# A change to a kernel

A Trainium2 kernel in raw Bass. Each change is traced through the code before it is run; then its result is given, and at the end why.

## The inputs

From the reference program:

~~~python
kernel_name = 'mk_recurrent_d1_jaxref_r4_a6d66e'
_drawn_inputs = setup_inputs
def setup_inputs(seed: int=0):
    np.random.seed(seed)
    _w = jnp.asarray
    def _L0_attn_setup():
        import jax, jax.numpy as jnp
        import numpy as np
        THETA = 10000.0
        def _rope_tables(seq_len, dk, dtype):
            pos = jnp.arange(seq_len, dtype=jnp.float32)[:, None]
            k = jnp.arange(dk // 2, dtype=jnp.float32)[None, :]
            angle = pos / THETA ** (2.0 * k / dk)
            return (jnp.sin(angle).astype(dtype), jnp.cos(angle).astype(dtype))
        def _apply_rope(t, sin, cos):
            even = t[..., 0::2]
            odd = t[..., 1::2]
            even_out = even * cos - odd * sin
            odd_out = even * sin + odd * cos
            out = jnp.stack([even_out, odd_out], axis=-1)
            return out.reshape(t.shape)
        key = jax.random.key(seed)
        ks = jax.random.split(key, 5)
        b, s, d = (2, 512, 256)
        std = np.sqrt(2.0 / (d + d))
        return {'x': jax.random.normal(ks[0], (b, s, d), dtype=jnp.float32), 'wq': jax.random.normal(ks[1], (d, d), dtype=jnp.float32) * std, 'wk': jax.random.normal(ks[2], (d, d), dtype=jnp.float32) * std, 'wv': jax.random.normal(ks[3], (d, d), dtype=jnp.float32) * std, 'wo': jax.random.normal(ks[4], (d, d), dtype=jnp.float32) * std}
    _L0_attn_in = _L0_attn_setup()
    def _L0_ffn_setup():
        import jax, jax.numpy as jnp
        import numpy as np
        DIM = 256
        HIDDEN = 768
        SCALE = 1.0 / 127.0
        def _dequant(w_int, dtype):
            return w_int.astype(dtype) * jnp.asarray(SCALE, dtype)
        key = jax.random.key(seed)
        k_x, k_g, k_u, k_d = jax.random.split(key, 4)
        x = jax.random.normal(k_x, (4, 512, DIM), dtype=jnp.float32)
        w_gate = jax.random.randint(k_g, (HIDDEN, DIM), -127, 128, dtype=jnp.int32)
        w_up = jax.random.randint(k_u, (HIDDEN, DIM), -127, 128, dtype=jnp.int32)
        w_down = jax.random.randint(k_d, (DIM, HIDDEN), -127, 128, dtype=jnp.int32)
        return {'x': x, 'w_gate': w_gate, 'w_up': w_up, 'w_down': w_down}
    _L0_ffn_in = _L0_ffn_setup()
    _d = {'L0_attn_x': _L0_attn_in['x'], 'L0_attn_wq': _L0_attn_in['wq'], 'L0_attn_wk': _L0_attn_in['wk'], 'L0_attn_wv': _L0_attn_in['wv'], 'L0_attn_wo': _L0_attn_in['wo'], 'L0_ffn_w_gate': _L0_ffn_in['w_gate'], 'L0_ffn_w_up': _L0_ffn_in['w_up'], 'L0_ffn_w_down': _L0_ffn_in['w_down']}
    _x0 = _d['L0_attn_x']
    _d['L0_attn_x'] = jax.random.normal(jax.random.fold_in(jax.random.key(seed), 1), (8, 1024, 256), dtype=_x0.dtype)
    del _x0
    return _d
def setup_inputs(seed=0):
    import zlib
    import numpy as np
    out = dict(_drawn_inputs(seed))
    spreads = {}
    factors = {}
    for name, (base, spread) in spreads.items():
        noise = np.random.default_rng([zlib.crc32(name.encode()), seed]).standard_normal(out[name].shape)
        drawn = base * np.exp(spread * noise) if base else spread * noise
        out[name] = jnp.asarray(drawn.astype(out[name].dtype))
    for name, factor in factors.items():
        out[name] = (out[name] * factor).astype(out[name].dtype)
    return out
~~~

## The kernel

This version passes the check below. Parts that the changes do not touch are left out, as marked.

~~~python
import concourse.bass as bass
from concourse import mybir
from contextlib import ExitStack
import struct
F32 = mybir.dt.float32
F16 = mybir.dt.float16
BF16 = mybir.dt.bfloat16
I32 = mybir.dt.int32
ACT = mybir.ActivationFunctionType
ALU = mybir.AluOpType
AX = mybir.AxisListType
P = 128
B, S, D = 8, 1024, 256
H, DK = 16, 16
# ... lines 15 to 20 left out
CH = 512
CT = CH // P
HALVES = S // CH
PAIRS = DK // 2
# ... lines 25 to 27 left out
VW = 32
PARTS = 2
STACK = 3 * DK
MAXROWS = 2
ROWS = STACK + MAXROWS
TILE = 64
# ... lines 34 to 43 left out
class Stage:
    def __init__(self, ctx, nc, name, k, per):
        self.sem = ctx.enter_context(nc.semaphore(name))
        self.k, self.per = k, per
        self.lead = per + 2
    def start(self, eng):
        eng.sem_inc(self.sem, self.lead * self.k)
    def after(self, step, count=None):
        loop, off = step
        count = self.k if count is None else count
        return loop * (self.per * self.k) + ((off + self.lead) * self.k + count)
def hold(eng, sem):
    eng.sem_inc(sem, 1)
def earlier(step, n):
    return step[0], step[1] - n
class Chain:
    def __init__(self, eng, sem):
        self.eng, self.sem, self.n = eng, sem, 0
    def __call__(self, instruction):
        instruction.then_inc(self.sem, 1)
        self.n += 1
        self.eng.wait_ge(self.sem, self.n)
def project_phase(nc, ps, keep, x, wq, wk, wv, wo, w_gate, w_up, w_down, cs, scratch):
    q_parts_d, k_parts_d, v_d, gate_d = scratch
    ident, identh, woT, gs, g_st = keep["ident"], keep["identh"], keep["woT"], keep["gs"], keep["g_st"]
    pick, future, exp_table, s_c = keep["pick"], keep["future"], keep["exp_table"], keep["s_c"]
    ctx = ExitStack()
    with ctx:
        sb = lambda n, s, d: ctx.enter_context(nc.sbuf_tensor(n, s, d))
        sem = lambda n: ctx.enter_context(nc.semaphore(n))
        stage = lambda n, k: Stage(ctx, nc, n, k, HALVES)
        wqkT = sb("wqkT", [P, 2, KD, 4, P], F16)
        wvT = sb("wvT", [P, 2, KD, D], F16)
        winv = sb("winv", [P, 4], F32)
        wguT = sb("wguT", [P, 2, MH, KD, P], F16)
# ... lines 79 to 84 stand in the diff
        mv = sb("mv", [P, CT, 2], F32)
        ve = sb("ve", [P, CT], F32)
        rstd = sb("rstd", [P, CT], F32)
        xn = sb("xn", [P, CT, D], F32)
        xh = sb("xh", [P, CT, D], F16)
        xl = sb("xl", [P, CT, D], F16)
        xTh = sb("xTh", [P, HALVES, CT, KD, P], F16)
        xTl = sb("xTl", [P, HALVES, CT, KD, P], F16)
        vs = sb("vs", [P, CT, H, VW], F32)
        s_trig = [sem(f"s_trig{c}") for c in range(HALVES)]
        s_ones = sem("s_ones")
        s_cast = sem("s_cast")
        s_max, s_maxT, s_scale = sem("s_max"), sem("s_maxT"), sem("s_scale")
        s_whi, s_wlo = sem("s_whi"), sem("s_wlo")
        s_held = sem("s_held")
        s_unfilled = sem("s_unfilled")
        s_wload = [sem(f"s_wload{i}") for i in range(4)]
        s_iload = [sem(f"s_iload{i}") for i in range(3)]
        s_ints = [sem(f"s_ints{i}") for i in range(3)]
        s_prep = sem("s_prep")
        s_wt = sem("s_wt")
        x_ld = [stage(f"x_ld{i}", 0) for i in range(2)]
        ln_stat, ln_aggr = stage("ln_stat", 1), stage("ln_aggr", 1)
        ln_ve, ln_rs, ln_xn = stage("ln_ve", 1), stage("ln_rs", 1), stage("ln_xn", 1)
        x_hi, x_lo = stage("x_hi", 1), stage("x_lo", 1)
        t_hi, t_lo = stage("t_hi", 16), stage("t_lo", 16)
        q_pe, k_pe, v_pe = stage("q_pe", 1), stage("k_pe", 1), stage("v_pe", 1)
        rot_mul, rot_add = stage("rot_mul", 2), stage("rot_add", 2)
        part_hi = stage("part_hi", 2)
        part_lo = stage("part_loq", 1), stage("part_lok", 1)
        v_act = stage("v_act", 1)
        gu_pe, silu, hid = stage("gu_pe", MH), stage("silu", MH), stage("hid", MH)
        LOW_POOL = 4
        hid_hi = stage("hid_hi", MH)
        lo_pool, lo_dve = stage("lo_pool", LOW_POOL), stage("lo_dve", MH - LOW_POOL)
# ... lines 120 to 123 left out
        x_v = x.rearrange("b (c a p) d -> b c p a d", c=HALVES, p=P)
        def x_arrived(eng, step):
            b, c = step
            if c >= HALVES:
                b, c = b + 1, c - HALVES
            eng.wait_ge(x_ld[c].sem, b * 16 + 16)
            return c
        def stats(dve, step):
            c = x_arrived(dve, step)
            dve.wait_ge(ln_aggr.sem, ln_aggr.after(earlier(step, 1)))
            for a in range(CT):
                ins = dve.bn_stats(st[:, a], xs[:, c, a])
            ins.then_inc(ln_stat.sem, 1)
            dve.wait_ge(ln_rs.sem, ln_rs.after(earlier(step, 1)))
            dve.wait_ge(ln_xn.sem, ln_xn.after(earlier(step, 1)))
            dve.wait_ge(ln_stat.sem, ln_stat.after(step))
            hold(dve, s_held)
            for a in range(CT):
                ins = dve.bn_aggr(mv[:, a], st[:, a])
            ins.then_inc(ln_aggr.sem, 1)
        def normalise(dve, step):
            c = step[1] % HALVES
# ... lines 146 to 152 left out
        def inverse_root(pool, step):
            pool.wait_ge(ln_xn.sem, ln_xn.after(earlier(step, 1)))
            pool.wait_ge(ln_aggr.sem, ln_aggr.after(step))
            hold(pool, s_held)
# ... lines 157 to 159 left out
        def high_tokens(act, step):
            act.wait_ge(t_hi.sem, t_hi.after(earlier(step, 1)))
            act.wait_ge(ln_xn.sem, ln_xn.after(step))
            act.activation(xh[:, :, :], xn[:, :, :], ACT.Copy).then_inc(x_hi.sem, 1)
# ... lines 164 to 167 left out
        def transpose_tokens(sp, step):
            c = step[1] % HALVES
            for src, dst, ready, done in ((xh, xTh, x_hi, t_hi), (xl, xTl, x_lo, t_lo)):
                sp.wait_ge(ready.sem, ready.after(step))
                hold(sp, s_held)
                sp.dma_start_transpose(dst[:, c].rearrange("p a k t -> p (a k) t"),
                                       src.rearrange("p a d -> p (a d)")[:, :]).then_inc(done.sem, 16)
        tq = [sb(f"rot{i}", [P, 2, 2, CH], F32) for i in range(2)]
        rr = [sb(f"rr{i}", [P, 2, CH], F32) for i in range(2)]
        parts = [[sb(f"parts{i}{j}", [P, PARTS, 2, CH], F16) for j in range(2)] for i in range(2)]
        NH = 4
        sg = sb("sg", [P, NH, CH], F32)
        h32 = sb("h32", [P, NH, CH], F32)
        hh = sb("hh", [P, MH, CH], F16)
        hl = sb("hl", [P, MH, CH], F16)
        raw = tq[1].rearrange("p t e s -> p (t e s)").rearrange("p (w d) -> p w d", d=D)
        rawi = sb("rawi", [P, 3 * MH, D], I32)
        rawh = sb("rawh", [P, 3 * MH, D], F16)
        wmax = sb("wmax", [P, 4], F32)
        wmaxT = sb("wmaxT", [4, 1], F32)
        ones4 = sb("ones4", [4, P], F32)
        diag4 = sb("diag4", [4, 4], F32)
        wbits = sb("wbits", [P, 4], I32)
        wscale = sb("wscale", [P, 4], F32)
        W_BANK = (4, 5, 0, 1)
        MAX_BANK = 7
        SCALED = 6
        def weight_pieces(i):
            if i < 2:
                view = lambda kd, eo: ps[:, W_BANK[i], kd * D:(kd + 1) * D].rearrange("p (h i two) -> p two i h", i=PAIRS, two=2)[:, eo]
                part = lambda hl, kd, eo: wqkT[:, hl, kd, 2 * i + eo, :].rearrange("p (i h) -> p i h", h=H)
                return [(part(0, kd, eo), part(1, kd, eo), view(kd, eo)) for kd in range(KD) for eo in range(2)]
            w = (wvT if i == 2 else woT)
            return [(w[:, 0].rearrange("p k e -> p (k e)"), w[:, 1].rearrange("p k e -> p (k e)"), ps[:, W_BANK[i], :])]
        qk_dst = [d.rearrange("b (r p) s -> b p r s", p=P) for d in (q_parts_d, k_parts_d)]
        gate_v = gate_d.rearrange("b (c a p) d -> b c p a d", c=HALVES, p=P)
        v_v = v_d.rearrange("b (c a) p e -> b c p a e", c=HALVES)
# ... lines 205 to 212 stand in the diff
                    chunk((B - 1, c), c + 1 < HALVES)
            @block.sync
            def _(sp):
                for s in (t_hi, t_lo, qk_st, v_st, g_st):
                    s.start(sp)
                sp.dma_start(xs[:, 0], x_v[0, 0]).then_inc(x_ld[0].sem, 16)
                for i, w in enumerate((wq, wk, wv, wo)):
                    sp.dma_start(raw[:, 2 * i:2 * i + 2, :], w.rearrange("(m p) d -> p m d", p=P)).then_inc(s_wload[i], 16)
                sp.dma_start(xs[:, 1], x_v[0, 1]).then_inc(x_ld[1].sem, 16)
                for i, w in enumerate((w_gate, w_up)):
                    sp.dma_start(rawi[:, MH * i:MH * (i + 1), :], w.rearrange("(m p) d -> p m d", p=P)).then_inc(s_iload[i], 16)
                def load_trig(c):
                    for t in range(2):
                        sp.dma_start(trig[:, t, :, c * CH:(c + 1) * CH], cs[:, t, :, c * CH:(c + 1) * CH]).then_inc(s_trig[c], 16)
                def transpose_ints(i):
                    sp.wait_ge(s_cast, i + 1)
                    dst = wguT[:, i].rearrange("p m k t -> p (m k) t") if i < 2 else wdT.rearrange("p k m t -> p (k m) t")
                    sp.dma_start_transpose(dst[:, :, :], rawh[:, MH * i:MH * (i + 1), :].rearrange("p m d -> p (m d)")).then_inc(s_ints[i], 16)
                transpose_tokens(sp, (0, 0))
                load_trig(0)
                sp.dma_start(rawi[:, 2 * MH:3 * MH, :].rearrange("p (a m) e -> p a (m e)", a=2),
                             w_down.rearrange("(a p) e -> p a e", p=P)).then_inc(s_iload[2], 16)
                transpose_ints(0)
                transpose_ints(1)
                load_trig(1)
# ... lines 238 to 249 stand in the diff
                        sp.wait_ge(gu_pe.sem, gu_pe.after(earlier(step, 1)))
                        transpose_tokens(sp, nxt(step))
                    for i in range(2):
                        sp.wait_ge(part_lo[i].sem, part_lo[i].after(step))
                        sp.dma_start(qk_dst[i][b, :, :, c * CH:(c + 1) * CH],
                                     parts[i][c].rearrange("p a e s -> p (a e) s")[:, :, :]).then_inc(qk_st.sem, 16)
                    sp.wait_ge(v_act.sem, v_act.after(step))
                    sp.dma_start(v_v[b, c], vs.rearrange("p a h v -> p a (h v)")[:, :, :]).then_inc(v_st.sem, 16)
                    sp.wait_ge(gate_act.sem, gate_act.after(step))
                    sp.dma_start(gate_v[b, c], gs[:, c]).then_inc(g_st.sem, 16)
                over_batches(sp, chunk)
                for s in (qk_st, v_st):
                    sp.wait_ge(s.sem, s.after((B - 1, HALVES - 1)))
            def slot_user(step, m):
                return (step, m - NH) if m >= NH else (earlier(step, 1), MH + m - NH)
            def wait_low(eng, step, m):
                if m < LOW_POOL:
                    eng.wait_ge(lo_pool.sem, lo_pool.after(step, m + 1))
                else:
                    eng.wait_ge(lo_dve.sem, lo_dve.after(step, m - LOW_POOL + 1))
            def low_part(eng, step, i):
                eng.wait_ge(rot_add.sem, rot_add.after(step, i + 1))
                eng.wait_ge(part_hi.sem, part_hi.after(step, i + 1))
                eng.tensor_tensor(parts[i][step[1]][:, 1], rr[i][:, :, :], parts[i][step[1]][:, 0],
                                  ALU.subtract).then_inc(part_lo[i].sem, 1)
            def low(eng, step, m):
                if m in (0, LOW_POOL):
                    eng.wait_ge(down_pe.sem, down_pe.after(earlier(step, 1)))
                eng.wait_ge(hid_hi.sem, hid_hi.after(step, m + 1))
                eng.tensor_tensor(hl[:, m], h32[:, m % NH], hh[:, m], ALU.subtract).then_inc((lo_pool if m < LOW_POOL else lo_dve).sem, 1)
            @block.vector
            def _(dve):
                for s in (ln_stat, ln_aggr, ln_xn, rot_mul, hid, part_lo[0], lo_dve):
                    s.start(dve)
                for s in (keep["max_dve"], keep["mx_join"]):
                    s.start(dve)
                for i in range(2):
                    ins = dve.memset(keep["mxp"][i][:, :, :, :], MASKED)
                ins.then_inc(s_unfilled, 1)
                dve.wait_ge(s_unfilled, 1)
                def weight_max(i):
                    dve.wait_ge(s_wload[i], 16)
                    dve.tensor_reduce(wmax[:, i:i + 1], raw[:, 2 * i:2 * i + 2, :].rearrange("p m d -> p (m d)"), axis=AX.X,
                                      op=ALU.max, apply_absolute_value=True).then_inc(s_max, 1)
                def weight_low(i):
                    dve.wait_ge(s_whi, i + 1)
                    for hi, lo, src in weight_pieces(i):
                        ins = dve.scalar_tensor_tensor(out=lo, in0=src, scalar=wscale[:, i:i + 1], in1=hi,
                                                       op0=ALU.mult, op1=ALU.subtract)
                    ins.then_inc(s_wlo, 1)
                stats(dve, (0, 0))
                for i in range(3):
                    weight_max(i)
                normalise(dve, (0, 0))
                weight_max(3)
                ch = Chain(dve, s_scale)
                dve.wait_ge(s_maxT, 1)
                ch(dve.tensor_reduce(wmaxT[:, :], ps[0:4, MAX_BANK, 0:P], axis=AX.X, op=ALU.max))
                dve.wait_ge(s_prep, 2)
                ch(dve.tensor_tensor(diag4[:, :], ident[0:4, 0:4], wmaxT[:, :].to_broadcast([4, 4]), ALU.mult))
                dve.wait_ge(s_maxT, 2)
                ch(dve.tensor_copy(wscale[:, :], ps[:, MAX_BANK, P:P + 4]))
                ch(dve.tensor_scalar(wbits[:, :], wscale[:, :].bitcast(I32), EXP_BITS, None, ALU.bitwise_and))
                ch(dve.tensor_scalar(wbits[:, :], wbits[:, :], float(LEAST << 23), None, ALU.max))
# ... lines 314 to 326 stand in the diff
                    dve.wait_ge(s_trig[c], 32)
                    dve.wait_ge(rot_add.sem, rot_add.after(earlier(step, 1), i + 1))
                    dve.wait_ge(pe_stage.sem, pe_stage.after(step))
                    for t in range(2):
                        ins = dve.tensor_tensor(tq[i][:, t], ps[:, (Q0, K0)[i]:(Q0, K0)[i] + 2, :],
                                                trig[:, t, :, c * CH:(c + 1) * CH], ALU.mult)
                    ins.then_inc(rot_mul.sem, 1)
                def hidden(step, m):
                    before, mb = slot_user(step, m)
                    dve.wait_ge(hid_hi.sem, hid_hi.after(before, mb + 1))
                    wait_low(dve, before, mb)
                    dve.wait_ge(silu.sem, silu.after(step, m + 1))
                    dve.scalar_tensor_tensor(out=h32[:, m % NH], in0=ps[:, FFN[m] + 1, :], scalar=QSCALE * HSCALE,
# ... lines 340 to 353 stand in the diff
                    for m in range(LOW_POOL, MH):
# ... lines 355 to 362 stand in the diff
                for s in (ln_ve, ln_rs, x_lo, rot_add, part_lo[1], lo_pool):
                    s.start(pool)
                prep = Chain(pool, s_prep)
                prep(pool.memset(ident[:, :], 0.0))
# ... lines 367 to 383 stand in the diff
                    ch(pool.memset(future[:, :, :, :], 0.0))
                    for turned, base in ((0, 0), (1, TILE), (1, -TILE)):
                        ch(pool.affine_select(out=pick[:, turned], in_=pick[:, turned], compare_op=ALU.not_equal, fill=1.0,
                                              base=base, pattern=[[-1, P]], channel_multiplier=1))
                    ch(pool.affine_select(out=future[:, 0], in_=future[:, 0], compare_op=ALU.is_ge, fill=MASKED,
                                          base=0, pattern=[[0, 4], [-1, P]], channel_multiplier=1))
                    for lo in (0, TILE):
                        f = future[:, 1, :, lo:lo + TILE]
                        ch(pool.affine_select(out=f, in_=f, compare_op=ALU.is_ge, fill=MASKED,
                                              base=lo - TILE, pattern=[[0, 4], [-1, TILE]], channel_multiplier=1))
                    ch(pool.memset(future[TILE:P, 1, :, TILE:P], MASKED))
                    ch(pool.memset(exp_table[:, :], 0.0))
                def rotated(step, i):
                    pool.wait_ge(part_hi.sem, part_hi.after(earlier(step, 1), i + 1))
                    pool.wait_ge(part_lo[i].sem, part_lo[i].after(earlier(step, 1)))
                    pool.wait_ge(rot_mul.sem, rot_mul.after(step, i + 1))
                    pool.tensor_tensor(rr[i][:, :, :], tq[i][:, :, 0, :], tq[i][:, :, 1, :], ALU.add).then_inc(rot_add.sem, 1)
# ... lines 401 to 420 stand in the diff
                    ins.then_inc(s_whi, 1)
                def cast_ints(i):
                    act.wait_ge(s_iload[i], 16)
                    act.activation(rawh[:, MH * i:MH * (i + 1), :], rawi[:, MH * i:MH * (i + 1), :], ACT.Copy).then_inc(s_cast, 1)
                high_tokens(act, (0, 0))
                act.wait_ge(s_wt, 4)
# ... lines 427 to 437 stand in the diff
                    act.activation(parts[i][step[1]][:, 0], rr[i][:, :, :], ACT.Copy).then_inc(part_hi.sem, 1)
                def values(step):
                    act.wait_ge(s_prep, 7)
                    act.wait_ge(v_st.sem, v_st.after(earlier(step, 1)))
                    act.wait_ge(v_pe.sem, v_pe.after(step))
                    act.activation(vs[:, :, :, 0:DK].rearrange("p a h v -> p (a h) v"),
                                   ps[:, V0:V0 + 2, :].rearrange("p c (h v) -> p (c h) v", v=DK),
                                   ACT.Copy).then_inc(v_act.sem, 1)
                def gate(step, m):
                    before, mb = slot_user(step, m)
                    act.wait_ge(hid.sem, hid.after(before, mb + 1))
                    act.wait_ge(gu_pe.sem, gu_pe.after(step, m + 1))
                    act.activation(sg[:, m % NH], ps[:, FFN[m], :], ACT.Silu, scale=QSCALE).then_inc(silu.sem, 1)
                def high(step, m):
                    if m == 0:
                        act.wait_ge(down_pe.sem, down_pe.after(earlier(step, 1)))
# ... lines 454 to 463 stand in the diff
                    high_part(step, 1)
                    gate(step, 1)
                    high(step, 0)
                    gate(step, 2)
                    gate(step, 3)
                    high(step, 1)
                    high(step, 2)
                    for m in range(4, MH):
                        gate(step, m)
                        high(step, m - 1)
                    high(step, MH - 1)
                    act.wait_ge(g_st.sem, g_st.after(earlier(step, 2)))
                    for j in range(2):
                        act.wait_ge(down_pe.sem, down_pe.after(step, j + 1))
                        act.activation(gs[:, step[1], 2 * j:2 * j + 2].rearrange("p a d -> p (a d)"), ps[:, V0 + j, :],
                                       ACT.Silu, scale=QSCALE / HSCALE).then_inc(gate_act.sem, 1)
                over_batches(act, chunk)
            @block.tensor
            def _(pe):
                for s in (q_pe, k_pe, v_pe, gu_pe, down_pe, keep["max_pe"]):
                    s.start(pe)
                pe.wait_ge(s_prep, 3)
                for i in range(4):
                    pe.wait_ge(s_wload[i], 16)
                    for kd in range(KD):
                        for m in range(KD):
                            o = (kd * KD + m) * P
                            ins = pe.transpose(ps[:, W_BANK[i], o:o + P], raw[:, 2 * i + m, kd * P:(kd + 1) * P], ident[:, :])
                    ins.then_inc(s_wt, 1)
                pe.wait_ge(s_max, 4)
                pe.transpose(ps[0:4, MAX_BANK, 0:P], wmax[:, :], ident[:, :]).then_inc(s_maxT, 1)
# ... lines 495 to 501 stand in the diff
                        else:
                            pe.wait_ge(s_c, 9)
                        queries_by_keys(pe, ps, keep, s_held, (0, 0), u, T0)
                def chunk(step, more):
                    pe.wait_ge(t_hi.sem, t_hi.after(step))
                    pe.wait_ge(t_lo.sem, t_lo.after(step))
                    c = step[1]
                    products = ((xTh, 0), (xTl, 0), (xTh, 1))
                    terms = [(kd, xx, wp) for kd in range(KD) for xx, wp in products]
                    for i, done in enumerate((q_pe, k_pe)):
                        pe.wait_ge(s_wlo, i + 1)
                        pe.wait_ge(hid.sem, hid.after(earlier(step, 1), (MH, MH - 1)[i]))
                        for eo in range(2):
                            for n, (kd, xx, wp) in enumerate(terms):
                                ins = pe.matmul(ps[:, (Q0, K0)[i] + eo, :], wqkT[:, wp, kd, 2 * i + eo, :], xx[:, c, :, kd, :],
                                                start=n == 0, stop=n == len(terms) - 1)
                            if eo == 1:
                                ins.then_inc(done.sem, 1)
                            peek(step, f"{'qk'[i]}{eo}")
                    pe.wait_ge(gate_act.sem, gate_act.after(earlier(step, 1)))
                    pe.wait_ge(s_wlo, 3)
                    for a in range(CT):
                        for n, (kd, xx, wp) in enumerate(terms):
                            ins = pe.matmul(ps[:, V0 + a // 2, (a % 2) * D:(a % 2 + 1) * D], xx[:, c, a, kd, :],
                                            wvT[:, wp, kd, :], start=n == 0, stop=n == len(terms) - 1)
                    ins.then_inc(v_pe.sem, 1)
                    for m in range(MH):
                        if m < 2:
                            pe.wait_ge(rot_mul.sem, rot_mul.after(step, m + 1))
                        elif m == 2:
                            pe.wait_ge(v_act.sem, v_act.after(step))
                        else:
                            pe.wait_ge(hid.sem, hid.after(step, {3: 1, 4: 2, 5: 4}[m]))
                        for gu in range(2):
# ... lines 536 to 569 left out
                over_batches(pe, chunk)
PEEKS = ({"ffn1": 0, "ffn2": 1, "ffn3": 2, "ffn4": 3, "down0": 4, "down2": 5, "down4": 6},
         {"q0": 7, "q1": 8, "k0": 9, "ffn1": 10, "ffn2": 11, "ffn3": 12, "ffn4": 13, "down0": 14, "down2": 15, "down4": 16})
PEEKED = sum(len(p) for p in PEEKS)
# ... lines 574 to 602 left out
def load_stacks(sp, keep, parts_d, step):
# ... lines 604 to 606 left out
    for t in range(2):
        h, r = slice(g * GH + t * PAIR, g * GH + (t + 1) * PAIR), t * TILE
        sp.dma_start(qs[r:r + 2 * DK], q_v[b, 0:2 * DK, h]).then_inc(ld, 16)
        sp.dma_start(qs[r + 2 * DK:r + 3 * DK], q_v[b, 0:DK, h]).then_inc(ld, 16)
        sp.dma_start(ks[r:r + DK], k_v[b, 0:DK, h]).then_inc(ld, 16)
        sp.dma_start(ks[r + DK:r + 3 * DK], k_v[b, 0:2 * DK, h]).then_inc(ld, 16)
# ... lines 613 to 646 left out
def attention_phase(nc, ps, keep, x, scratch, out):
    q_parts_d, k_parts_d, v_d, gate_d = scratch
    ident, identh, woT, escale, oscale = (keep[n] for n in ("ident", "identh", "woT", "escale", "oscale"))
# ... lines 650 to 662 left out
    with ctx:
        sb = lambda n, s, d: ctx.enter_context(nc.sbuf_tensor(n, s, d))
# ... lines 665 to 677 left out
        gt = sb("gt", [P, HALVES, CT, D], F32)
        xt = sb("xt", [P, HALVES, CT, D], F32)
        zt = sb("zt", [P, HALVES, CT, D], F32)
# ... lines 681 to 683 left out
        s_held = sem("s_held2")
# ... lines 685 to 692 left out
        o_ld = [sem(f"o_ld{c}") for c in range(HALVES)]
        t_hi, t_lo, t_tr, t_ev, t_wo, t_out, t_mul, t_add = (Stage(ctx, nc, n, 1, QB) for n in (
            "ta_hi", "ta_lo", "t_tr", "t_ev", "t_wo", "t_out", "t_mul", "t_add"))
        o_st = [Stage(ctx, nc, f"o_st{c}", 16, 1) for c in range(HALVES)]
        O0, M0 = 2 * SLOTS, 2 * SLOTS + 1
        parts_d = q_parts_d, k_parts_d
        halves = lambda d: d.rearrange("b (c a p) d -> b c p a d", c=HALVES, p=P)
# ... lines 700 to 704 left out
        def ahead(step, n):
            b, g = step
            return not isinstance(b, int) or b * NG + g + n < B * NG
# ... lines 708 to 738 left out
        with nc.Block() as block:
            LAST = B - 1, NG - 1
            def over_groups(group, last_group):
                for b in range(B):
# ... lines 743 to 747 left out
            def output_tiles(step):
                b, g = step
                tiles = ((b - 2, QB - 1), (b - 1, 0)) if g == 0 else ((b - 1, 2 * g - 1), (b - 1, 2 * g))
                return [None if isinstance(t[0], int) and t[0] < 0 else t for t in tiles]
            last_tiles = [(B - 2, t) for t in range(2 * (NG - 1) - 1, QB)] + [(B - 1, t) for t in range(CT)]
            end_tiles = [(B - 1, t) for t in range(CT, QB)]
# ... lines 754 to 774 left out
            def _(sp):
# ... lines 776 to 794 left out
                def load_output(b, c):
                    if isinstance(b, int) and b == 0 and c == 0:
                        sp.wait_ge(g_st.sem, g_st.after((B - 1, HALVES - 1)))
# ... lines 798 to 824 left out
                store_output(B - 2, 1)
                load_output(B - 1, 1)
                store_output(B - 1, 0)
# ... lines 828 to 830 left out
                sp.wait_ge(o_st[0].sem, o_st[0].after((B - 1, 0)))
                sp.wait_ge(o_st[1].sem, o_st[1].after((B - 2, 0)))
                sp.wait_ge(s_stored, 16 * len(end_tiles))
            @block.gpsimd
            def _(pool):
                for s in (mx_parts, causal, t_hi, t_lo, t_mul, t_add):
                    s.start(pool)
                def split_max(step):
                    pool.wait_ge(mx_ld.sem, mx_ld.after(earlier(step, 1)))
                    pool.wait_ge(mx_neg.sem, mx_neg.after(step))
                    hold(pool, s_held)
# ... lines 842 to 844 left out
                def mask(step, n):
                    s, hs = EXPU[diag_units[n]]
                    pool.wait_ge(expo.sem, expo.after(step, diag_units[n] + 1))
                    hold(pool, s_held)
                    for at in diagonal(s):
                        blk = probs(step, s).rearrange("p (t j) s -> p t j s", t=2)[:, :, hs[0]:hs[-1] + 1, at:at + P]
                        pool.affine_select(out=blk, in_=blk, compare_op=ALU.is_ge, fill=0.0, base=0,
                                           pattern=[[0, 2], [0, len(hs)], [1, P]], channel_multiplier=-1).then_inc(causal.sem, 1)
# ... lines 853 to 912 left out
            def _(dve):
                for s in (mx_neg, o_rec, o_norm):
                    s.start(dve)
                def normalise(step, c):
# ... lines 917 to 922 left out
                    dve.reciprocal(rec[:, c], o[:, :, DK]).then_inc(o_rec.sem, 1)
                    dve.wait_ge(o_rec.sem, o_rec.after(step, c + 1))
                    dve.tensor_tensor(an[b % 2][:, c * CT:(c + 1) * CT, g * GH * DK:(g + 1) * GH * DK].rearrange("p q (h e) -> p q h e", e=DK),
                                      o[:, :, 0:DK].rearrange("p (q h) e -> p q h e", h=GH),
                                      rec[:, c].rearrange("p (q h) -> p q h", h=GH).unsqueeze(3).to_broadcast([P, CT, GH, DK]),
# ... lines 928 to 1003 left out
            def _(act):
# ... lines 1005 to 1007 left out
                act.activation(exp_table[:, :], exp_table[:, :], ACT.Exp).then_inc(s_held, 1)
# ... lines 1009 to 1022 left out
                def take_output(step, c):
                    act.wait_ge(o_pe.sem, o_pe.after(earlier(step, 1), c + 1))
                    act.wait_ge(pv_pe.sem, pv_pe.after(step, HALF_STEPS if c == 0 else NSTEP))
                    act.activation(ot[:, c], ps[:, O0, :], ACT.Copy).then_inc(o_act.sem, 1)
                def take_tile(tile, bank):
                    act.wait_ge(t_wo.sem, t_wo.after(earlier(tile, TILES)))
                    act.wait_ge(t_tr.sem, t_tr.after(tile))
                    act.activation(aT[:, tile[1] % TILES], ps[:, bank, 0:D].bitcast(F16).rearrange("p (l k t) -> p l k t", l=2, k=KD),
                                   ACT.Copy).then_inc(t_ev.sem, 1)
                def take_product(tile, bank):
                    act.wait_ge(t_mul.sem, t_mul.after(earlier(tile, TILES)))
                    act.wait_ge(t_wo.sem, t_wo.after(tile))
                    act.activation(ws[:, tile[1] % TILES], ps[:, bank, D:2 * D], ACT.Copy, scale=out_scale).then_inc(t_out.sem, 1)
# ... lines 1036 to 1061 left out
            def _(pe):
# ... lines 1063 to 1065 left out
                def keys_by_queries(step, u):
# ... lines 1067 to 1077 left out
                    hold(pe, s_held)
# ... lines 1079 to 1118 left out
                def transpose_tile(tile, bank):
                    pe.wait_ge(t_lo.sem, t_lo.after(tile))
                    for lo in range(2):
                        for kd in range(KD):
                            o = (lo * KD + kd) * P
                            ins = pe.transpose(ps[:, bank, 0:D].bitcast(F16)[:, o:o + P],
                                               ah[:, tile[1] % TILES, lo, kd * P:(kd + 1) * P], identh[:, :])
# ... lines 1126 to 1133 left out
                for n, (ms, u) in enumerate(first_maxima):
# ... lines 1135 to 1138 left out
                    queries_by_keys(pe, ps, keep, s_held, ms, u, slot_of(n - len(first_maxima)))
                    if (ms, u) == ((0, 0), NM - 1):
                        transpose_max((0, 0))
                def group(step, prev):
                    todo = maxima_of(step)
                    tiles = output_tiles(step)
                    for n in range(TURNS):
                        if ORDER[n] == "E":
                            keys_by_queries(step, E_TURN.index(n))
                        if ORDER[n] == "M" and M_TURN.index(n) < len(todo):
                            wait_slot(pe, step, n)
                            queries_by_keys(pe, ps, keep, s_held, *todo[M_TURN.index(n)], slot_of(n))
# ... lines 1151 to 1206 left out
def program(nc, x, wq, wk, wv, wo, w_gate, w_up, w_down, cs, out):
    nc.disable_value_cache = True
    q_parts_d = nc.dram_tensor("q_parts_d", [B, PARTS * 2 * P, S], F16).ap()
    k_parts_d = nc.dram_tensor("k_parts_d", [B, PARTS * 2 * P, S], F16).ap()
    v_d = nc.dram_tensor("v_d", [B, QB, P, H * VW], F32).ap()
    gate_d = nc.dram_tensor("gate_d", [B, S, D], F32).ap()
    with ExitStack() as ctx:
        ps = ctx.enter_context(nc.psum_tensor("ps", [P, 8, 512], F32))
        keep = {"ident": ctx.enter_context(nc.sbuf_tensor("ident", [P, P], F32)),
                "identh": ctx.enter_context(nc.sbuf_tensor("identh", [P, P], F16)),
                "woT": ctx.enter_context(nc.sbuf_tensor("woT", [P, 2, KD, D], F16)),
                "oscale": ctx.enter_context(nc.sbuf_tensor("oscale", [P, 1], F32)),
                "pick": ctx.enter_context(nc.sbuf_tensor("pick", [P, 2, P], BF16)),
                "future": ctx.enter_context(nc.sbuf_tensor("future", [P, 2, 4, P], BF16)),
                "exp_table": ctx.enter_context(nc.sbuf_tensor("exp_table", [1, 1], F32)),
                "s_c": ctx.enter_context(nc.semaphore("s_c")),
                "escale": ctx.enter_context(nc.sbuf_tensor("escale", [P, 1], F32)),
                "gs": ctx.enter_context(nc.sbuf_tensor("gs", [P, HALVES, CT, D], F32)),
                "qs": [ctx.enter_context(nc.sbuf_tensor(f"qs{g}", [P, PAIR, S], F16)) for g in range(NG)],
                "ks": [ctx.enter_context(nc.sbuf_tensor(f"ks{g}", [P, PAIR, S], F16)) for g in range(NG)],
                "mxp": [ctx.enter_context(nc.sbuf_tensor(f"mxp{i}", [P, GH, QB, SLOTS_Q], F32)) for i in range(2)],
# ... lines 1228 to 1230 left out
                "qk_ld": [ctx.enter_context(nc.semaphore(f"qk_ld{g}")) for g in range(NG)],
                "g_st": Stage(ctx, nc, "g_st", 16, HALVES)}
# ... lines 1233 to 1235 left out
def kernel(**inputs):
# ... lines 1237 to 1247 left out
    angle = _np.arange(S, dtype=f)[:, None] / f(10000.0) ** (f(2.0) * _np.arange(PAIRS, dtype=f)[None, :] / f(DK))
# ... lines 1249 to 1252 left out
    args.append(nc.dram_tensor("out_dram", (B, S, D), F32, kind="ExternalOutput").ap())
# ... lines 1254 to 1256 left out
~~~

## The check

Each version is built for the chip and then run in the instruction-level simulator with its race detector on. The run must end, and the outputs must be finite and agree with the reference within bounds. A version can fail by a data race, a semaphore race, a deadlock, NaN or inf, wrong values, a read of memory that it has not written, or a refusal by the build. The simulator fills memory that was never written with NaN and refuses most reads of bytes that still belong to an earlier tile. The race detector takes semaphore waits and drains, with what follows from them, as order. Queue order serves between TensorE's matmuls and transposes, except in the row-tile case below; on another engine it does not order a compute instruction's write after an earlier compute instruction's read, whatever the distance. It also counts as data races, when nothing orders them, two engines on one PSUM bank and 32-partition quadrant, reads included; two matmuls from different row tiles of one tiling mode into one bank and quadrant; and two Pool instructions in which different Q7 cores both read or both write the same 16 partitions, the cores being counted from each operand's start partition. A wait on an engine's compute instruction covers its earlier compute instructions. Most reads of SBUF or PSUM bytes last written under another tensor's name are refused, padding included.

## Change 1, to the kernel above

~~~diff
--- before.py
+++ after.py
@@ -79,6 +79,7 @@
         wdT = sb("wdT", [P, KD, MH, P], F16)
         trig = sb("trig", [P, 2, 2, S], F32)
         table = sb("table1", [1, 1], F32)
+        warm = sb("warm", [1, 2], F32)
         negh = sb("negh", [P, CT], F32)
         xs = sb("xs", [P, 2, CT, D], F32)
         st = sb("st", [P, CT, 6], F32)
@@ -205,8 +206,14 @@
         with nc.Block() as block:
             def nxt(step):
                 return step[0], step[1] + 1
+            def is_last(b):
+                return isinstance(b, int) and b == B - 1
+            def is_first(step):
+                return isinstance(step[0], int) and step == (0, 0)
             def over_batches(eng, chunk):
-                with eng.Fori(0, B - 1) as b:
+                for c in range(HALVES):
+                    chunk((0, c), True)
+                with eng.Fori(1, B - 1) as b:
                     for c in range(HALVES):
                         chunk((b, c), True)
                 for c in range(HALVES):
@@ -238,12 +245,12 @@
                 transpose_ints(2)
                 def chunk(step, more):
                     b, c = step
-                    if isinstance(b, int) and c == 0:
+                    if is_last(b) and c == 0:
                         sp.wait_ge(qk_st.sem, qk_st.after((0, HALVES - 1)))
                         sp.wait_ge(s_ones, NG)
                         for g in range(NG - 1):
                             load_stacks(sp, keep, (q_parts_d, k_parts_d), (0, g))
-                    if not isinstance(b, int):
+                    if not is_last(b):
                         sp.wait_ge(ln_xn.sem, ln_xn.after(step))
                         sp.dma_start(xs[:, c], x_v[b + 1, c]).then_inc(x_ld[c].sem, 16)
                     if more:
@@ -314,13 +321,14 @@
                 ch(dve.tensor_scalar(wscale[:, :].bitcast(I32), wbits[:, :], -1.0, float((254 + TARGET) << 23), ALU.mult, ALU.add))
                 assert ch.n == SCALED
                 ch(dve.tensor_scalar(winv[:, :].bitcast(I32), wbits[:, :], 1.0, float(-(TARGET << 23)), ALU.mult, ALU.add))
+                stats(dve, (0, 1))
                 weight_low(0)
                 weight_low(1)
                 ch(dve.scalar_tensor_tensor(out=keep["escale"][:, :], in0=winv[:, 0:1], scalar=1.0 / DK ** 0.5, in1=winv[:, 1:2],
                                             op0=ALU.mult, op1=ALU.mult))
                 ch(dve.tensor_tensor(keep["oscale"][:, :], winv[:, 2:3], winv[:, 3:4], ALU.mult))
                 def peek(step, place):
-                    if isinstance(step[0], int) and place in PEEKS[step[1]]:
+                    if is_last(step[0]) and place in PEEKS[step[1]]:
                         maximum(dve, ps, keep, (0, 0), PEEKS[step[1]][place], T0)
                 def rotate(step, i, pe_stage):
                     c = step[1]
@@ -340,14 +348,19 @@
                                              in1=sg[:, m % NH], op0=ALU.mult, op1=ALU.mult).then_inc(hid.sem, 1)
                 def chunk(step, more):
                     if more:
-                        stats(dve, nxt(step))
+                        if not is_first(step):
+                            stats(dve, nxt(step))
                         normalise(dve, nxt(step))
+                    if is_first(step):
+                        weight_low(2)
                     peek(step, "q0")
                     peek(step, "q1")
                     rotate(step, 0, q_pe)
                     peek(step, "k0")
                     rotate(step, 1, k_pe)
                     low_part(dve, step, 0)
+                    if is_first(step):
+                        weight_low(3)
                     for m in range(MH):
                         peek(step, f"ffn{m}")
                         hidden(step, m)
@@ -355,8 +368,6 @@
                         low(dve, step, m)
                     for n in range(CT + 1):
                         peek(step, f"down{n}")
-                weight_low(2)
-                weight_low(3)
                 over_batches(dve, chunk)
             @block.gpsimd
             def _(pool):
@@ -367,17 +378,13 @@
                 prep(pool.affine_select(out=ident[:, :], in_=ident[:, :], compare_op=ALU.not_equal, fill=1.0,
                                         base=0, pattern=[[-1, P]], channel_multiplier=1))
                 prep(pool.memset(ones4[:, :], 1.0))
-                prep(pool.memset(table[:, :], 0.0))
+                prep(pool.memset(warm[:, :], 0.0))
+                pool.memset(table[:, :], 0.0)
                 prep(pool.memset(negh[:, :], -0.5))
                 for g in range(NG):
                     pool.memset(keep["ks"][g].rearrange("p j s -> p (j s)").bitcast(F32), MAX_UNITS).then_inc(s_ones, 1)
                 inverse_root(pool, (0, 0))
                 low_tokens(pool, (0, 0))
-                prep(pool.memset(vs[:, :, :, :], 0.0))
-                prep(pool.memset(vs[:, :, :, DK:DK + 1], 1.0))
-                prep(pool.memset(identh[:, :], 0.0))
-                prep(pool.affine_select(out=identh[:, :], in_=identh[:, :], compare_op=ALU.not_equal, fill=1.0,
-                                        base=0, pattern=[[-1, P]], channel_multiplier=1))
                 def constants():
                     ch = Chain(pool, s_c)
                     ch(pool.memset(pick[:, :, :], 0.0))
@@ -401,20 +408,27 @@
                 def chunk(step, more):
                     if more:
                         inverse_root(pool, nxt(step))
+                        if is_first(step):
+                            prep(pool.memset(vs[:, :, :, :], 0.0))
+                            prep(pool.memset(vs[:, :, :, DK:DK + 1], 1.0))
+                            prep(pool.memset(identh[:, :], 0.0))
+                            prep(pool.affine_select(out=identh[:, :], in_=identh[:, :], compare_op=ALU.not_equal, fill=1.0,
+                                                    base=0, pattern=[[-1, P]], channel_multiplier=1))
                         low_tokens(pool, nxt(step))
                     rotated(step, 0)
                     rotated(step, 1)
                     low_part(pool, step, 1)
                     for m in range(LOW_POOL):
                         low(pool, step, m)
-                constants()
+                    if is_first(step):
+                        constants()
                 over_batches(pool, chunk)
             @block.scalar
             def _(act):
                 for s in (x_hi, part_hi, v_act, silu, hid_hi, gate_act):
                     s.start(act)
                 act.wait_ge(s_prep, 4)
-                act.activation(table[:, :], table[:, :], ACT.Copy).then_inc(s_held, 1)
+                act.activation(warm[:, 1:2], warm[:, 0:1], ACT.Silu).then_inc(s_held, 1)
                 def weight_high(i):
                     for hi, lo, src in weight_pieces(i):
                         ins = act.activation(hi, src, ACT.Copy, scale=wscale[:, i:i + 1])
@@ -427,11 +441,9 @@
                 act.wait_ge(s_scale, SCALED)
                 weight_high(0)
                 weight_high(1)
+                weight_high(2)
                 cast_ints(0)
-                weight_high(2)
                 cast_ints(1)
-                weight_high(3)
-                cast_ints(2)
                 def high_part(step, i):
                     act.wait_ge(qk_st.sem, qk_st.after(earlier(step, 2)))
                     act.wait_ge(rot_add.sem, rot_add.after(step, i + 1))
@@ -454,10 +466,13 @@
                     act.wait_ge(hid.sem, hid.after(step, m + 1))
                     act.activation(hh[:, m], h32[:, m % NH], ACT.Copy).then_inc(hid_hi.sem, 1)
                 def chunk(step, more):
-                    if step[1] == 0:
+                    if step[1] == 0 and not is_first(step):
                         act.activation(table[:, :], table[:, :], ACT.Silu).then_inc(s_held, 1)
                     if more:
                         high_tokens(act, nxt(step))
+                    if is_first(step):
+                        weight_high(3)
+                        cast_ints(2)
                     high_part(step, 0)
                     values(step)
                     gate(step, 0)
@@ -495,7 +510,7 @@
                 pe.wait_ge(s_scale, 2)
                 pe.matmul(ps[:, MAX_BANK, P:P + 4], ones4[:, :], diag4[:, :], start=True, stop=True).then_inc(s_maxT, 1)
                 def peek(step, place):
-                    if isinstance(step[0], int) and place in PEEKS[step[1]]:
+                    if is_last(step[0]) and place in PEEKS[step[1]]:
                         u = PEEKS[step[1]][place]
                         if u:
                             pe.wait_ge(keep["max_dve"].sem, keep["max_dve"].after((0, 0), u))
~~~

### Trace

1. The hunks in order.
- New SBUF tensor `warm` [1,2].
- `is_last` and `is_first` are added. `over_batches` peels batch 0, and `Fori` now runs 1..6.
- SP: the stack-load and x-load guards become `is_last(b)`.
- DVE: `stats(dve, (0, 1))` moves ahead of `weight_low(0)`. `peek` is gated by `is_last`. `weight_low(2)` and `weight_low(3)` move into chunk (0,0); they touch PSUM banks 0 and 1, `s_whi` and `s_wlo`.
- Pool: `warm` takes count 4 of `s_prep`, and the `table` memset loses its increment. The `vs` and `identh` work (counts 6 to 9) and `constants()` move into chunk (0,0).
- ACT: the warm-up becomes Silu on `warm`. `weight_high(2)` goes before the casts; `weight_high(3)` and `cast_ints(2)` move into chunk (0,0). The `table` Silu is skipped at the first step.
- PE: `peek` is gated by `is_last`.

2. Peeling. Is any step run twice or dropped? Python gives (0,0),(0,1), the loop gives b=1..6, and the tail gives (7,0),(7,1): 16 chunks. `after` is `loop*per*k + (off+lead)*k+count`, so (0,2) and (1,0) give one value and `earlier((1,0),1)=(1,-1)` equals (0,1). With k=1, lead=4: `after((0,1))`=6 and `after((1,-1))`=2-1+4+1=6. The counts are continuous.

3. SP guards. For b=0, `not is_last(0)` loads `x_v[1,c]`. For a loop register, `isinstance` is false, so it loads up to `x_v[7,c]` at b=6. At b=7 there is no load, and the stacks of batch 0 are fetched after `qk_st.after((0,1))`, as before. Peeks occur only at b=7, where both DVE and PE are gated by the same expression, so the counts of `max_pe` and `max_dve` stay paired. Unseen lines of the PE chunk could hold another `isinstance` test; they are not printed and carry no weight here.

4. `stats` for (0,1), early. It waits `x_ld[1]` >= 16, issued by SP before any SP wait on later work. Then `ln_aggr.after((0,0))` protects `st`, while `ln_rs.after((0,0))` and `ln_xn.after((0,0))` protect `mv` from Pool's and DVE's reads. `inverse_root(pool,(0,0))` and `normalise(dve,(0,0))` are both earlier in their queues, so the waits are met. In chunk (0,0) `not is_first` skips it, chunk (0,1) does (0,2), and chunk (1,0) does (1,1): each exactly once. (0,2) waits `x_ld[0]` >= 32, supplied by SP's chunk (0,0) load after `ln_xn.after((0,0))`.

5. `warm` and `table`. `s_prep`: ident 1, affine 2, ones4 3, warm 4, negh 5. ACT waits 4, then reads `warm[0,0]`, written by Pool under that name, and writes `warm[0,1]`. Who orders the bare `table` memset before ACT's first Silu on it at (1,0)? ACT has waited `s_prep` >= 7 in `values((0,0))`, and the memset comes before count 5 on Pool; a wait on a later instruction covers it. The waits at 2 (DVE) and 3 (PE) keep their meaning. Between (1,0) and (2,0) the in-place `table` accesses are separated by ACT waits such as `hid`, which follow from later ACT increments (`silu`, `hid_hi`).

6. `vs` and identh. Could `values((0,0))` hang at 7? Pool in chunk (0,0) runs `inverse_root((0,1))`, needing `ln_xn.after((0,0))` and `ln_aggr.after((0,1))`, both produced by DVE before its chunk needs anything from Pool other than `ln_rs` of (0,1). Counts 6 to 9 then follow with only self-waits. The padding of `vs` is thus written before `v_act`, and SP's store waits for `v_act`. `identh` is first used in the later phase.

7. Pool core overlap. `future[TILE:P, ...]` starts at partition 64, so a different core serves those partitions than in the preceding `low(pool, ...)`. The Trainium skill's GPSIMD Engine Reference warns that consecutive Pool instructions do not order the cores. Here `ch(...)` on `pick` waits for its own completion, which covers the four `low` instructions, and every later constant is chained. The next chunk begins after the chain's last wait. PE's `wait_ge(s_c, 9)` is in the peek path at b=7.

8. Weight 2. ACT does high 0, 1, 2 before the casts; DVE's `weight_low(2)` waits `s_whi` >= 3 and sits before `rotate`. PE's V product waits `s_wlo` >= 3. DVE has first to finish `normalise((0,1))`, whose partner `ln_rs` comes from step 6. No edge returns to V.

9. Weight 3. Its transposed image stays in bank 1 (`W_BANK[3]`) longer, until after `low_part(dve,(0,0),0)`. Can PE write bank 1 by then? The lines giving `Q0`, `K0`, `V0`, `FFN` are left out, but the unchanged waits narrow them. Q writes after `s_wlo` 1, K after 2, V after 3; none waited for 4 in the checked kernel, where any of them on bank 1 would have had no order with `weight_low(3)`. So bank 1 is in none of those pairs.
FFN is the remaining question: previously `rot_mul` also covered `weight_low(3)`, and now it does not. FFN m=0 waits `rot_mul` 1, m=1 `rot_mul` 2, m=2 `v_act`: the releases of the Q, K and V pairs. m=3, 4, 5 wait `hid` 1, 2, 4, releases of earlier FFN pairs, and the next Q and K wait `hid` 6 and 5. Down products are read from `V0 + j`. The three pairs rotate among six banks, leaving 0 and 1 outside. The next users are the peeks at b=7.

10. Same bank between ACT and DVE. `weight_low(3)` waits `s_whi` >= 4, so the read of bank 1 by ACT ends first; PE's transposes ended at `s_wt` 4. The Trainium skill's PSUM page treats engines on one bank and quadrant as colliding, reads included; that semaphore separates them.

11. Cycle test for ACT chunk (0,0). `high_tokens((0,1))` needs `t_hi.after((0,0))`, issued by SP before `transpose_ints(0)`, and `ln_xn` of (0,1), before `weight_low(2)` on DVE. Then `cast_ints(2)` needs `s_iload[2]`, also issued before SP's cast waits. SP's `transpose_ints(2)` waits `s_cast` 3 before SP's chunks; nothing ACT does up to that cast needs an SP chunk. DVE's `low_part` needs `part_hi` 1, after `weight_high(3)` on ACT, so `weight_low(3)` finds `s_whi` at 4. PE's FFN operands arrive through SP ints 0 and 1, whose casts precede the chunk.

12. Legality and space. Silu on [1,1] F32 in SBUF is an ordinary ACTIVATE. `warm` adds 8 bytes a partition; the full total cannot be formed because `SLOTS_Q` is unprinted. `woT` is now finished within chunk (0,0), long before its phase.

13. Weighing: no cycle, lost count or unordered byte was reached. The riskiest access is the late read of bank 1 by `weight_low(3)` beside PE's FFN products; the `rot_mul`, `v_act` and `hid` waits show those products reuse the Q, K and V pairs only, and `dve.wait_ge(s_whi, i + 1)` closes the ACT side. The forecast is a pass, with residual doubt in the unseen bank constants.

Verdict before the run: it passes the check (chance of passing: 86 in 100).

### Result

The version passed the check. It also gave the right result on a Trainium2 chip.

## Why change 1 passed

A near version failed with a data race:

~~~text
RaceCondition: Single-core race (core 0)
READ(table1) without proper synchronization with prior op WRITE(table1) which is Activation instruction #1, but this READ is only synchronized with Activation instructions through #0.
Prior Instruction I-1485 : ACT Activation wait:S[s_prep]>=4 out=[dt.float32@table1_set:[[1, 1], [1, 1]]] in=[dt.float32@table1_set:[[1, 1], [1, 1]], 0, 1, 0] func=ActivationFunctionType.Copy  update:S[s_held]++1
Current Instruction I-1504 : ACT Activation out=[dt.float32@table1_set:[[1, 1], [1, 1]]] in=[dt.float32@table1_set:[[1, 1], [1, 1]], 0, 1, 0] func=ActivationFunctionType.Silu  update:S[s_held]++1
~~~

From that version to this one:

~~~diff
--- before.py
+++ after.py
@@ -80,4 +80,5 @@
         trig = sb("trig", [P, 2, 2, S], F32)
         table = sb("table1", [1, 1], F32)
+        warm = sb("warm", [1, 2], F32)
         negh = sb("negh", [P, CT], F32)
         xs = sb("xs", [P, 2, CT, D], F32)
@@ -378,5 +379,6 @@
                                         base=0, pattern=[[-1, P]], channel_multiplier=1))
                 prep(pool.memset(ones4[:, :], 1.0))
-                prep(pool.memset(table[:, :], 0.0))
+                prep(pool.memset(warm[:, :], 0.0))
+                pool.memset(table[:, :], 0.0)
                 prep(pool.memset(negh[:, :], -0.5))
                 for g in range(NG):
@@ -427,5 +429,5 @@
                     s.start(act)
                 act.wait_ge(s_prep, 4)
-                act.activation(table[:, :], table[:, :], ACT.Copy).then_inc(s_held, 1)
+                act.activation(warm[:, 1:2], warm[:, 0:1], ACT.Silu).then_inc(s_held, 1)
                 def weight_high(i):
                     for hi, lo, src in weight_pieces(i):
@@ -465,5 +467,5 @@
                     act.activation(hh[:, m], h32[:, m % NH], ACT.Copy).then_inc(hid_hi.sem, 1)
                 def chunk(step, more):
-                    if step[1] == 0:
+                    if step[1] == 0 and not is_first(step):
                         act.activation(table[:, :], table[:, :], ACT.Silu).then_inc(s_held, 1)
                     if more:
~~~

The easiest place to break was ACT's start. In the near version the warm-up `act.activation(table[:, :], table[:, :], ACT.Copy)` wrote `table`, and chunk (0,0) then read it in the in-place Silu. The message names this pair: I-1485, Activation #1, and I-1504, synchronized only through #0. The rule comes from the message and the check: ACT's queue order is not enough for a read after a write; a wait or an explicit drain must cover the write. The waits printed between them (`t_hi` and `ln_xn` in `high_tokens`, `s_wt`, `s_scale`, `s_iload[0]` and `s_iload[1]`) follow from no increment made after that Copy.

Here the warm-up is `act.activation(warm[:, 1:2], warm[:, 0:1], ACT.Silu)`. It reads a column that Pool wrote before `s_prep` reached 4 and writes another that nothing reads. `if step[1] == 0 and not is_first(step)` drops the early `table` access. The first one is at (1,0), after `values` waited `s_prep` >= 7, which covers Pool's bare memset. From (1,0) to (2,0), `hid` waits depend on later ACT `silu` increments and so cover the earlier Silu.

The kernel before the change had the same Copy and Silu, but `cast_ints(2)` stood between them. Its wait on `s_iload[2]` covers the Copy: SP issues that load after `transpose_tokens(sp, (0, 0))`, which waits for ACT's `x_hi` increment, made after the Copy. The change moves `cast_ints(2)` behind the Silu's place in chunk (0,0), and that order is lost.

The trace in hindsight. The forecast was right. Step 5 decided it: `warm` has separate read and write columns, `s_prep` >= 7 covers the `table` memset, and `hid` waits order the later in-place Silus. It did not ask what the Silu at (0,0) would have met after the old Copy on `table`, which is the near version's race. Step 9 rests on left-out `FFN`, `Q0`, `K0` and `V0`; "leaving 0 and 1 outside" is inferred for the FFN products. For Q, K and V it follows, since each takes two neighbouring banks and a pair without bank 1 is also without bank 0. The pass settles the doubt about bank 1 under `weight_low(3)` and the possible cycle of step 11 for this version.

To carry over. When the first trip is peeled out of a hardware loop and setup work moves into it, check each in-place access at the start of the trip against the last same-engine write before it, and find a wait or an explicit drain that still stands between them and covers that write.
